# A change to a kernel

A Trainium2 kernel in raw Bass. Each change is traced through the code before it is run; then its result is given, and at the end why.

## The inputs

The reference program's inputs, by name, type and shape:

~~~text
x: float32 [32, 64, 128]
ctx_1024: float32 [32, 1601, 128]
mask_BxS2_bk0: bool [32, 1601]
L0_xattn_ln_x_g: float32 [128]
L0_xattn_ln_x_b: float32 [128]
L0_xattn_ln_l_g: float32 [128]
L0_xattn_ln_l_b: float32 [128]
L0_xattn_Wq: float32 [128, 1024]
L0_xattn_Wkv: float32 [128, 2048]
L0_xattn_Wout: float32 [1024, 128]
L0_xattn_ln_o_g: float32 [128]
L0_xattn_ln_o_b: float32 [128]
L0_attn_Wq: float32 [128, 128]
L0_attn_bq: float32 [128]
L0_attn_Wk: float32 [128, 128]
L0_attn_bk: float32 [128]
L0_attn_Wv: float32 [128, 128]
L0_attn_bv: float32 [128]
L0_attn_Wo: float32 [128, 128]
L0_attn_bo: float32 [128]
L0_attn_slopes: float32 [16]
L0_ffn_clip_x: float32 [1]
L0_ffn_clip_down: float32 [1]
L0_ffn_w_gate: float32 [352, 128]
L0_ffn_w_up: float32 [352, 128]
L0_ffn_w_down: float32 [128, 352]
~~~

## The kernel

This version passes the check below. Parts that the changes do not touch are left out, as marked.

~~~python
from contextlib import ExitStack
import numpy as np
import concourse.bass as bass
from concourse import mybir
F32 = mybir.dt.float32
F16 = mybir.dt.float16
BF16 = mybir.dt.bfloat16
U8 = mybir.dt.uint8
I32 = mybir.dt.int32
ALU = mybir.AluOpType
ACT = mybir.ActivationFunctionType
AX = mybir.AxisListType
B, M, N, D, H, E = 32, 64, 1601, 128, 16, 64
HQ = H * M
PAIRS = B // 2
P = 128
HALF = HQ // 2
LAG = 2
RING = 4
SRING = 2
EPS = 1e-5
AH, AE = 16, 8
FF = 352
FC = [(0, 128), (128, 128), (256, 96)]
TOK = B * M
MAGIC = 12582912.0
QMAX = 127.0
NEG16, NEG32 = -60000.0, -1e30
LATE = dict(scales=4, round=[5, 6], awT=8, fwT=[9, 10], fwdT=11, wdrow=12)
class Plan:
    def __init__(self, first, at):
# ... lines 32 to 37 left out
        self.CTX_DMAS = 3 if self.PAIRED else 2
        self.LAT = 1 if self.PAIRED else 2
        self.steps = []
        for tile in range(self.TILES):
            self.steps += [(tile, None)] if self.PAIRED and tile < 2 else [(tile, 0), (tile, 1)]
        self.STEPS = len(self.steps)
# ... lines 44 to 49 left out
        self.at = at
        self.POOL_LO = [t for t in range(self.STEPS) if t not in at["DVE_LO"]]
    def rows(self, t):
        tile, half = self.steps[t]
        return P if half is None or tile > 1 else (M, self.TAIL)[tile]
    def chunk(self, tile):
        return self.CH - 1 if tile == 1 else tile - 2
    def row_jobs(self, t):
        return [m for m, step in enumerate(self.at["T"]) if step == t]
    def query_jobs(self, t):
        return [j for j, step in enumerate(self.at["Q"]) if step == t]
    def max_jobs(self, t):
        j0 = self.JOB_MAX + sum(u for w, u in self.at["MAX"].items() if w < t)
        return range(j0, j0 + self.at["MAX"].get(t, 0))
WHOLE = Plan(0, dict(
    STATS={14: (0, 5), 15: (5, 9), 16: (9, 13)}, AGGR=17, RSTD=18, XHAT=20, MASK=21,
    T=[0, 1, 2, 3], Q=[4, 5, 6, 7], XT=8, XLO={9: (0, 3), 10: (3, 6), 11: (6, 9), 12: (9, 11), 13: (11, 13)},
    MAX={**{t: 3 for t in range(11, 21)}, 21: 2}, MT=23,
    DVE_LO=[4, 5, 6, 7], RDEN=8, UN=12,
    PROJ=[14, 15, 16, 17], M0=19, P0=19, X1=21, M1=22, P1=23, XH=24, XHT=25, XHT_OUT=26, QKV=27, QKV_OUT=28,
    VBLK=29, KEXP=[30, 31], SC=[34, 36], ALIBI=[35, 37], EXP=40, PT=[41, 43], PT_OUT=[42, 44],
    PV=45, CX=47, CXT=48, CXT_OUT=49, WO=50, X2=51, P2=51, XF=53))
WINDOW = Plan(N - 448, dict(
    STATS={4: (0, 4)}, AGGR=4, RSTD=5, XHAT=6, MASK=6,
    T=[0], Q=[0, 1, 1, 2], XT=2, XLO={3: (0, 4)}, MAX={2: 1, 3: 2, 4: 2, 5: 3}, MT=5,
    DVE_LO=[1, 7], RDEN=3, UN=6,
    PROJ=[8, 9], M0=10, P0=10, X1=11, M1=11, P1=12, XH=13, XHT=14, XHT_OUT=14, QKV=15, QKV_OUT=15,
    VBLK=16, KEXP=[16, 17], SC=[18, 20], ALIBI=[19, 21], EXP=22, PT=[23, 24], PT_OUT=[23, 24],
    PV=25, CX=26, CXT=27, CXT_OUT=27, WO=28, X2=29, P2=30, XF=31))
def program(nc, x, ctx, mask, lnx_g, lnx_b, lnl_g, lnl_b, wq, wkv, wout, lno_g, lno_b,
            a_wq, a_bq, a_wk, a_bk, a_wv, a_bv, a_wo, a_bo, slopes, clip_x, clip_d, w_gate, w_up, w_down, out):
    es = ExitStack()
    with es:
        sb = lambda name, shape, dt: es.enter_context(nc.sbuf_tensor(name, shape, dt))
        def happened(value):
            return not isinstance(value, int) or value > 0
        s_a_hi = es.enter_context(nc.semaphore("a_hi"))
        s_amax_ready = es.enter_context(nc.semaphore("amax_ready"))
        s_consts = es.enter_context(nc.semaphore("consts"))
        s_ctx_moments = es.enter_context(nc.semaphore("ctx_moments"))
        s_ctx_rstd = es.enter_context(nc.semaphore("ctx_rstd"))
        s_ctx_ve = es.enter_context(nc.semaphore("ctx_ve"))
        s_cxT_ready = es.enter_context(nc.semaphore("cxT_ready"))
        s_cx_ready = es.enter_context(nc.semaphore("cx_ready"))
        s_den_loaded = es.enter_context(nc.semaphore("den_loaded"))
        s_den_stored = es.enter_context(nc.semaphore("den_stored"))
        s_diag_ready = es.enter_context(nc.semaphore("diag_ready"))
        s_down_made = es.enter_context(nc.semaphore("down_made"))
        s_dsum_ready = es.enter_context(nc.semaphore("dsum_ready"))
        s_den_col = es.enter_context(nc.semaphore("den_col"))
        s_lnT_loaded = es.enter_context(nc.semaphore("lnT_loaded"))
        s_early_max = es.enter_context(nc.semaphore("early_max"))
        s_early_top = es.enter_context(nc.semaphore("early_top"))
        s_early_ready = es.enter_context(nc.semaphore("early_ready"))
        s_dve_link = es.enter_context(nc.semaphore("dve_link"))
        s_ff_jobs = es.enter_context(nc.semaphore("ff_jobs"))
        s_fwq_ready = es.enter_context(nc.semaphore("fwq_ready"))
        s_gate_made = es.enter_context(nc.semaphore("gate_made"))
        s_h_ready = es.enter_context(nc.semaphore("h_ready"))
        s_h_rounded = es.enter_context(nc.semaphore("h_rounded"))
        s_hmax_row = es.enter_context(nc.semaphore("hmax_row"))
        s_hmax_one = es.enter_context(nc.semaphore("hmax_one"))
        s_hgmax_ready = es.enter_context(nc.semaphore("hgmax_ready"))
        s_hmax_ready = es.enter_context(nc.semaphore("hmax_ready"))
        s_hq_ready = es.enter_context(nc.semaphore("hq_ready"))
        s_hscale_ready = es.enter_context(nc.semaphore("hscale_ready"))
        s_ident = es.enter_context(nc.semaphore("ident"))
        s_ident_cast = es.enter_context(nc.semaphore("ident_cast"))
        s_in_aw = es.enter_context(nc.semaphore("in_aw"))
        s_in_fw = es.enter_context(nc.semaphore("in_fw"))
        s_in_lat = es.enter_context(nc.semaphore("in_lat"))
        s_in_small = es.enter_context(nc.semaphore("in_small"))
        s_in_wq = es.enter_context(nc.semaphore("in_wq"))
        s_in_wkv = es.enter_context(nc.semaphore("in_wkv"))
        s_in_wout = es.enter_context(nc.semaphore("in_wout"))
        s_in_rows = es.enter_context(nc.semaphore("in_rows"))
        s_maps_ready = es.enter_context(nc.semaphore("maps_ready"))
        s_late_made = es.enter_context(nc.semaphore("late_made"))
        s_late_act = es.enter_context(nc.semaphore("late_act"))
        s_late_dve = es.enter_context(nc.semaphore("late_dve"))
        s_jobs_made = es.enter_context(nc.semaphore("jobs_made"))
        s_jobs_taken = es.enter_context(nc.semaphore("jobs_taken"))
        s_kexp_ready = es.enter_context(nc.semaphore("kexp_ready"))
        s_lat_loaded = es.enter_context(nc.semaphore("lat_loaded"))
        s_lat_moments = es.enter_context(nc.semaphore("lat_moments"))
        s_lat_rstd = es.enter_context(nc.semaphore("lat_rstd"))
        s_lat_stored = es.enter_context(nc.semaphore("lat_stored"))
        s_lat_ve = es.enter_context(nc.semaphore("lat_ve"))
        s_lhat_ready = es.enter_context(nc.semaphore("lhat_ready"))
        s_lnT_ready = es.enter_context(nc.semaphore("lnT_ready"))
        s_lt_ready = es.enter_context(nc.semaphore("lt_ready"))
        s_mask32_ready = es.enter_context(nc.semaphore("mask32_ready"))
        s_mask_col = es.enter_context(nc.semaphore("mask_col"))
        s_maskbias_ready = es.enter_context(nc.semaphore("maskbias_ready"))
        s_negm_ready = es.enter_context(nc.semaphore("negm_ready"))
        s_out_stored = es.enter_context(nc.semaphore("out_stored"))
        s_pT_ready = es.enter_context(nc.semaphore("pT_ready"))
        s_pair_done = es.enter_context(nc.semaphore("pair_done"))
        s_moments_a = es.enter_context(nc.semaphore("moments_a"))
        s_moments_b = es.enter_context(nc.semaphore("moments_b"))
        s_rstd_a = es.enter_context(nc.semaphore("rstd_a"))
        s_rstd_b = es.enter_context(nc.semaphore("rstd_b"))
        s_ve_a = es.enter_context(nc.semaphore("ve_a"))
        s_ve_b = es.enter_context(nc.semaphore("ve_b"))
        s_pool_c = es.enter_context(nc.semaphore("pool_c"))
        s_probs_hi_ready = es.enter_context(nc.semaphore("probs_hi_ready"))
        s_probs_lo_dve = es.enter_context(nc.semaphore("probs_lo_dve"))
        s_probs_lo_pool = es.enter_context(nc.semaphore("probs_lo_pool"))
        s_probs_ready = es.enter_context(nc.semaphore("probs_ready"))
        s_qk_hi = es.enter_context(nc.semaphore("qk_hi"))
        s_qk_ready = es.enter_context(nc.semaphore("qk_ready"))
        s_raw_zero = es.enter_context(nc.semaphore("raw_zero"))
        s_rden_ready = es.enter_context(nc.semaphore("rden_ready"))
        s_scores_ready = es.enter_context(nc.semaphore("scores_ready"))
        s_sden_ready = es.enter_context(nc.semaphore("sden_ready"))
        s_attn_a = es.enter_context(nc.semaphore("attn_a"))
        s_attn_b = es.enter_context(nc.semaphore("attn_b"))
        s_self_scores = es.enter_context(nc.semaphore("self_scores"))
        s_setup_act = es.enter_context(nc.semaphore("setup_act"))
        s_setup_dve = es.enter_context(nc.semaphore("setup_dve"))
        s_setup_made = es.enter_context(nc.semaphore("setup_made"))
        s_sgu_ready = es.enter_context(nc.semaphore("sgu_ready"))
        s_shift_loaded = es.enter_context(nc.semaphore("shift_loaded"))
        s_sig_e = es.enter_context(nc.semaphore("sig_e"))
        s_silu_ready = es.enter_context(nc.semaphore("silu_ready"))
        s_smax_ready = es.enter_context(nc.semaphore("smax_ready"))
        s_sprobs_ready = es.enter_context(nc.semaphore("sprobs_ready"))
        s_x1_link = es.enter_context(nc.semaphore("x1_link"))
        s_xf_ready = es.enter_context(nc.semaphore("xf_ready"))
        s_tsc_shifted = es.enter_context(nc.semaphore("tsc_shifted"))
        s_uc_copied = es.enter_context(nc.semaphore("uc_copied"))
        s_ul_copied = es.enter_context(nc.semaphore("ul_copied"))
        s_un_ready = es.enter_context(nc.semaphore("un_ready"))
        s_up_made = es.enter_context(nc.semaphore("up_made"))
        s_values_done = es.enter_context(nc.semaphore("values_done"))
        s_vblk_ready = es.enter_context(nc.semaphore("vblk_ready"))
        s_x1_ready = es.enter_context(nc.semaphore("x1_ready"))
        s_x2_ready = es.enter_context(nc.semaphore("x2_ready"))
        s_x_loaded = es.enter_context(nc.semaphore("x_loaded"))
        s_xhT_ready = es.enter_context(nc.semaphore("xhT_ready"))
        s_xh_ready = es.enter_context(nc.semaphore("xh_ready"))
        s_xhat_ready = es.enter_context(nc.semaphore("xhat_ready"))
        s_xmax_row = es.enter_context(nc.semaphore("xmax_row"))
        s_xmax_one = es.enter_context(nc.semaphore("xmax_one"))
        s_xmax_ready = es.enter_context(nc.semaphore("xmax_ready"))
        s_xqT_ready = es.enter_context(nc.semaphore("xqT_ready"))
        s_xq_ready = es.enter_context(nc.semaphore("xq_ready"))
        s_xt_hi_ready = es.enter_context(nc.semaphore("xt_hi_ready"))
        s_xtT_hi = es.enter_context(nc.semaphore("xtT_hi"))
        s_xt_lo_ready = es.enter_context(nc.semaphore("xt_lo_ready"))
        s_y_ready = es.enter_context(nc.semaphore("y_ready"))
        s_ctx_loaded = [es.enter_context(nc.semaphore(f"ctx_loaded{k}")) for k in range(2)]
        lnT_dram = nc.dram_tensor("lnT_dram", [2, D, TOK], F16).ap()
        ltT_dram = nc.dram_tensor("ltT_dram", [2, D, TOK], F16).ap()
        lt_dram = nc.dram_tensor("lt_dram", [TOK, 2, D], F16).ap()
        den_dram = nc.dram_tensor("den_dram", [2, HQ], F32).ap()
# ... lines 206 to 222 left out
        lnT = sb("lnT", [P, 2, M], F16)
        ltT = sb("ltT", [P, 2, 2, M], F16)
        lt = sb("lt", [P, 2, 2, D], F16)
        st = sb("st", [P, WHOLE.CH, 6], F32)
        mv = sb("mv", [P, WHOLE.CH, 2], F32)
# ... lines 228 to 237 left out
        def words(at, *shape):
            n = int(np.prod(shape))
            v = arena[:, at:at + n]
            if len(shape) == 2:
                v = v.rearrange("p (a b) -> p a b", a=shape[0])
            if len(shape) == 3:
                v = v.rearrange("p (a b c) -> p a b c", a=shape[0], b=shape[1])
            return v
# ... lines 246 to 331 left out
        bank = [es.enter_context(nc.psum_tensor(f"bank{k}", [P, 512], F32)) for k in range(8)]
        ubank, sbank, jbank, abank = bank[0:2], bank[2:4], bank[4:6], bank[6:8]
        SETUP = ([("wq", 0), ("wq", 1), ("early", 0)] + [("wk", k) for k in range(4)] + [("A", k) for k in range(8)]
                 + [("wv", k) for k in range(4)] + [("B", k) for k in range(8)]
                 + [("lnT", k) for k in range(4)] + [("mask", WINDOW), ("mask", WHOLE)] + [("ltT", k) for k in range(4)])
        LAST = {"wq": "act", "wk": "act", "wv": "act", "B": "act", "ltT": "act",
                "early": "dve", "A": "dve", "mask": "dve", "lnT": "dve"}
        def setup_done(kind, k):
            q = SETUP.index((kind, k))
            who = LAST[kind]
            return {"act": s_setup_act, "dve": s_setup_dve}[who], sum(LAST[j] == who for j, _ in SETUP[:q + 1])
        def setup_bank(kind, k):
            return bank[SETUP.index((kind, k)) % 8]
        def setup_made(kind, k):
            return SETUP.index((kind, k)) + 1
        def head_of(hg, c):
            return 2 * (4 * (hg // 2) + c) + hg % 2
        def heads_of(t, k):
            cl, hg = divmod(k, 4)
            return t[:, cl, 8 * (hg // 2) + hg % 2:8 * (hg // 2) + 8:2, :]
        by_head = lambda bk: bk[:, :].rearrange("p (h d) -> p h d", h=4)
        SETUP_ACT = sum(LAST[j] == "act" for j, _ in SETUP)
        SETUP_DVE = sum(LAST[j] == "dve" for j, _ in SETUP)
        def rest_done(plan, b, t, back):
            t -= back
            if t < 0:
                b, t = b - 1, t + plan.STEPS
            if t in plan.at["DVE_LO"]:
                return s_probs_lo_dve, b * len(plan.at["DVE_LO"]) + plan.at["DVE_LO"].index(t) + 1
            return s_probs_lo_pool, b * len(plan.POOL_LO) + plan.POOL_LO.index(t) + 1
        def slot_of(plan, k, t):
            return (k * plan.STEPS + t) % RING
        def background(plan, i, since, s, tail):
            for back in range(2):
                if since > back:
                    tail(plan, i - 1 - back, s + back * 2 * plan.STEPS)
        def drain_pairs(plan, tail):
            for s in range(4 * plan.STEPS):
                if s < 2 * plan.STEPS:
                    tail(plan, PAIRS - 1, s)
                    tail(plan, PAIRS - 2, s + 2 * plan.STEPS)
                else:
                    tail(plan, PAIRS - 1, s)
        block = es.enter_context(nc.Block())
        @block.sync
        def _(sp):
            def load_ctx(plan, b, par):
                mid = plan.FIRST + plan.FULL * P
                sp.dma_start(raw[:, par, 0:plan.FULL, :], ctx[bass.ds(b, 1), plan.FIRST:mid, :].rearrange("o (p c) d -> (o p) c d", c=plan.FULL)).then_inc(s_ctx_loaded[par], 16)
                for half in range(2 if plan.PAIRED else 1):
                    sp.dma_start(raw[M * half:M * half + plan.TAIL, par, plan.FULL, :], ctx[bass.ds(b, 1), mid:N, :].rearrange("o p d -> (o p) d")).then_inc(s_ctx_loaded[par], 16)
            def load_queries(n):
                sp.dma_start(lnT[:, :, :], lnT_dram[:, :, bass.ds(n * M, M)].rearrange("s d q -> d s q")).then_inc(s_lnT_loaded, 16)
            def load_latents(n, par):
                cols_of = bass.ds(n * M, M)
                sp.dma_start(ltT[:, par, :, :], ltT_dram[:, :, cols_of].rearrange("s d q -> d s q")).then_inc(s_lat_loaded, 16)
                for half in range(2):
                    sp.dma_start(lt[M * half:M * half + M, par, :, :], lt_dram[cols_of, :, :]).then_inc(s_lat_loaded, 16)
            def load_rows(plan, n, par):
                sp.wait_ge(s_jobs_made, n * plan.JOBS + plan.JOB_MT)
                sp.dma_start(xtT_h[127:128, par, 0:plan.CH * P], onesrow[:, 0:plan.CH * P]).then_inc(s_shift_loaded, 16)
                sp.wait_ge(s_jobs_taken, n * plan.JOBS + plan.JOBS)
                sp.dma_start(mrow[0:1, :], mT[:, :]).then_inc(s_shift_loaded, 16)
                sp.dma_start(qkc_h[127:128, par, :], mT[:, :]).then_inc(s_shift_loaded, 16)
            def den_rows(b, par):
                sp.wait_ge(s_ul_copied, 2 * b + 2)
                sp.wait_ge(s_uc_copied, 2 * b + 2)
                if happened(b):
                    sp.wait_ge(s_rden_ready, b)
                sp.dma_start(dcol[:, 0, :], u_c[127:128, :]).then_inc(s_den_col, 16)
                sp.dma_start(dcol[:, 1, :], u_l[127:128, par, :]).then_inc(s_den_col, 16)
            def rden_rows(b, par):
                sp.wait_ge(s_rden_ready, b + 1)
                sp.dma_start(den_dram[par, :].rearrange("(p c) -> p c", p=P), rcol[:, :]).then_inc(s_den_stored, 16)
                sp.wait_ge(s_den_stored, 16 * b + 16)
                if happened(b):
                    sp.wait_ge(s_un_ready, b)
                sp.dma_start(rdenb, den_dram[par, :].partition_broadcast(P)).then_inc(s_den_loaded, 16)
            def load_x(p):
                if happened(p):
                    sp.wait_ge(s_x1_ready, p)
                sp.dma_start(xpair[:, :], x[bass.ds(p * 2, 2), :, :].rearrange("b q d -> (b q) d")).then_inc(s_x_loaded, 16)
            sp.dma_start(lat, x.rearrange("(a b) q d -> (b q) a d", b=2)).then_inc(s_in_lat, 16)
            sp.dma_start(wq_sb, wq).then_inc(s_in_wq, 16)
            sp.dma_start(wkv_sb, wkv).then_inc(s_in_wkv, 16)
            sp.dma_start(wout_sb, wout.rearrange("(c p) n -> p c n", p=P)).then_inc(s_in_wout, 16)
            for k, w in (("go", lno_g), ("bo", lno_b), ("abo", a_bo), ("abv", a_bv)):
                sp.dma_start(rows[k][:, :], w.partition_broadcast(P)).then_inc(s_in_rows, 16)
            for k, w in (("bq", a_bq), ("bk", a_bk)):
                sp.dma_start(cols[k][:, :], w.rearrange("(p o) -> p o", o=1)).then_inc(s_in_rows, 16)
            sp.dma_start(slope_row[:, :], slopes.partition_broadcast(P)).then_inc(s_in_rows, 16)
            sp.dma_start(clip_row[:, 0:1], clip_x.partition_broadcast(P)).then_inc(s_in_rows, 16)
            sp.dma_start(clip_row[:, 1:2], clip_d.partition_broadcast(P)).then_inc(s_in_rows, 16)
            def attention(plan):
                sp.wait_ge(s_raw_zero, 1)
                load_ctx(plan, 0, 0)
                load_ctx(plan, 1, 1)
                sp.wait_ge(s_lt_ready, 2)
                sp.dma_start(lt_dram[:, 0, :].rearrange("(a p) d -> p a d", p=P), lt_hi).then_inc(s_lat_stored, 16)
                sp.dma_start(lt_dram[:, 1, :].rearrange("(a p) d -> p a d", p=P), lt_lo).then_inc(s_lat_stored, 16)
                sp.wait_ge(s_lnT_ready, 2)
                sp.dma_start(lnT[:, :, :], lnT_all[:, :, 0:M]).then_inc(s_lnT_loaded, 16)
                sp.wait_ge(s_lnT_ready, 8)
                sp.dma_start(lnT_dram.rearrange("s d q -> d s q"), lnT_all).then_inc(s_lat_stored, 16)
                stored, count = setup_done("ltT", 3)
                sp.wait_ge(stored, count)
                sp.dma_start(ltT_dram.rearrange("s d q -> d s q"), ltT_all).then_inc(s_lat_stored, 16)
                sp.wait_ge(s_lat_stored, 64)
                load_latents(0, 0)
                sp.wait_ge(s_consts, 1)
                sp.wait_ge(s_jobs_made, plan.JOB_Q + 4)
                load_queries(1)
                load_rows(plan, 0, 0)
                sp.wait_ge(s_setup_act, SETUP_ACT)
                sp.wait_ge(s_setup_dve, SETUP_DVE)
                for k, w in enumerate((a_wq, a_wk, a_wv, a_wo)):
                    sp.dma_start(aw[:, k, :], w).then_inc(s_in_aw, 16)
                for g, w in enumerate((w_gate, w_up)):
                    sp.dma_start(fw[:, g, 0:2, :], w[0:256, :].rearrange("(c p) n -> p c n", p=P)).then_inc(s_in_fw, 16)
                    sp.dma_start(fw[0:96, g, 2, :], w[256:FF, :]).then_inc(s_in_fw, 16)
                sp.dma_start(fwd, w_down).then_inc(s_in_fw, 16)
                def body(i, since, last):
                    for k in range(2):
                        b, par = i * 2 + k, k
                        more = not (last and k == 1)
                        if more:
                            sp.wait_ge(s_scores_ready, b * plan.STEPS + 1)
                            load_latents(b + 1, 1 - par)
                        if not last:
                            sp.wait_ge(s_xt_lo_ready, b + 1)
                            load_ctx(plan, b + 2, par)
                        if since or k == 1:
                            den_rows(b - 1, 1 - par)
                        if not last:
                            sp.wait_ge(s_jobs_made, (b + 1) * plan.JOBS + plan.JOB_Q + 4)
                            load_queries(b + 2)
                        if since or k == 1:
                            rden_rows(b - 1, 1 - par)
                        if since and k == 0:
                            load_x(i - 1)
                        if more:
                            load_rows(plan, b + 1, 1 - par)
                body(0, 0, False)
                body(1, 1, False)
                with sp.Fori(2, PAIRS - 1) as i:
                    body(i, 2, False)
                body(PAIRS - 1, 2, True)
                den_rows(B - 1, 1)
                rden_rows(B - 1, 1)
                load_x(PAIRS - 1)
            sp.wait_ge(s_early_ready, 1)
            with sp.If(sp.value_load(early_flag[0:1, 0:1], min_val=0, max_val=1) == 0):
                attention(WINDOW)
            with sp.Else():
                attention(WHOLE)
            for j in range(4):
                sp.wait_ge(s_y_ready, j + 1)
                sp.dma_start(out[8 * j:8 * j + 8, :, :].rearrange("(a b) q d -> (b q) a d", b=2),
                             yout[:, j, :].rearrange("p (a d) -> p a d", a=4)).then_inc(s_out_stored, 16)
            sp.wait_ge(s_out_stored, 64)
        @block.gpsimd
        def _(pool):
            g = nc.gpsimd
            for plan in (WHOLE, WINDOW):
                op = g.memset(raw[:, :, plan.FULL, :], 0.0)
            op.then_inc(s_raw_zero, 1)
            g.memset(ident[:, :], 0.0).then_inc(s_pool_c, 1)
            g.memset(ones[:, :], 1.0)
            g.memset(bmask_tmp[:, :], 1.0)
            g.memset(nhalf[:, :], -0.5).then_inc(s_pool_c, 1)
            pool.wait_ge(s_pool_c, 2)
            g.affine_select(out=ident[:, :], in_=ident[:, :], pattern=[[-1, P]], compare_op=ALU.not_equal,
                            fill=1.0, base=0, channel_multiplier=1).then_inc(s_ident, 1)
            g.affine_select(out=blockmask[:, :], in_=bmask_tmp[:, :], pattern=[[-AE, AH]], compare_op=ALU.is_ge,
                            fill=0.0, base=0, channel_multiplier=1).then_inc(s_pool_c, 1)
            pool.wait_ge(s_pool_c, 3)
            g.affine_select(out=blockmask[:, :], in_=blockmask[:, :], pattern=[[AE, AH]], compare_op=ALU.is_ge,
                            fill=0.0, base=AE - 1, channel_multiplier=-1).then_inc(s_pool_c, 1)
            g.iota(dist[:, :], pattern=[[1, M]], base=0, channel_multiplier=-1, allow_small_or_imprecise_dtypes=True)
# ... lines 511 to 529 left out
            def ahead(plan, n, par, t):
                at, CH = plan.at, plan.CH
                if t == at["RSTD"]:
                    pool.wait_ge(s_ctx_moments, n + 1)
                    g.tensor_tensor(ve[:, 0:CH], mv[:, 0:CH, 1], epsrow[:, 0:CH], ALU.add).then_inc(s_ctx_ve, 1)
                    pool.wait_ge(s_ctx_ve, n + 1)
                    g.tensor_tensor(rstd[:, 0:CH], ve[:, 0:CH], nhalf[:, 0:CH], ALU.pow).then_inc(s_ctx_rstd, 1)
                if t == at["MASK"]:
                    pool.wait_ge(s_xhat_ready, n + 1)
                    g.tensor_copy(raw[:, par, 0:CH, 127:128], mask_row[plan][:, bass.ds(n, 1), :].rearrange("p o c -> p c o")).then_inc(s_mask_col, 1)
            def prep(plan, n, par, t):
                at, CH = plan.at, plan.CH
                if t == at["XT"]:
                    g.tensor_copy(maskbias[:, par, 0:CH], mask_bias[plan][:, bass.ds(n, 1), :].rearrange("p o c -> p (o c)")).then_inc(s_maskbias_ready, 1)
                if t in at["XLO"]:
                    c0, c1 = at["XLO"][t]
                    pool.wait_ge(s_xt_hi_ready, n + 1)
                    op = g.tensor_tensor(xt_l[:, par, c0:c1, 0:127], raw[:, par, c0:c1, 0:127], xt_h[:, par, c0:c1, 0:127], ALU.subtract)
                    if c1 == CH:
                        op.then_inc(s_xt_lo_ready, 1)
            def rest(plan, i, k, t):
                if t in plan.at["DVE_LO"]:
                    return
                gg, r, slot = (i * 2 + k) * plan.STEPS + t, plan.rows(t), slot_of(plan, k, t)
                pool.wait_ge(s_probs_hi_ready, gg + 1)
                g.tensor_tensor(p_l[0:r, slot, :], p32[0:r, slot, :], p_h[0:r, slot, :], ALU.subtract).then_inc(s_probs_lo_pool, 1)
# ... lines 556 to 575 left out
            def attention(plan):
                for t in range(plan.STEPS):
                    ahead(plan, 0, 0, t)
                for t in range(plan.STEPS):
                    prep(plan, 0, 0, t)
                    ahead(plan, 1, 1, t)
                def body(i, since, last):
                    for s in range(2 * plan.STEPS):
                        k, t = divmod(s, plan.STEPS)
                        rest(plan, i, k, t)
                        if not (last and k == 1):
                            prep(plan, i * 2 + k + 1, 1 - k, t)
                        if not last:
                            ahead(plan, i * 2 + k + 2, k, t)
                        background(plan, i, since, s, tail)
# ... lines 591 to 602 left out
        def _(act):
# ... lines 604 to 611 left out
            for kind, k in SETUP:
# ... lines 613 to 618 left out
                if kind == "lnT":
                    act.wait_ge(s_setup_dve, setup_done(kind, k)[1])
                    a.activation(lnT_all[:, 0, 512 * k:512 * k + 512], lnT32[:, k % 2, :], ACT.Copy).then_inc(s_lnT_ready, 1)
                if kind == "ltT":
                    act.wait_ge(s_setup_made, setup_made(kind, k))
                    a.activation(ltT_all[:, k // 2, 1024 * (k % 2):1024 * (k % 2) + 1024], bk[:, :].bitcast(F16), ACT.Copy).then_inc(s_setup_act, 1)
# ... lines 625 to 630 left out
            def late_weights(s):
                if s == 1:
                    act.wait_ge(s_in_rows, 9 * 16)
                    a.activation(sig[:, :], clip_row[:, :], ACT.Exp, scale=-1.0).then_inc(s_sig_e, 1)
                if s == LATE["awT"]:
                    act.wait_ge(s_late_made, 1)
                    a.activation(awT[:, :, :].rearrange("p k d -> p (k d)"), abank[0][:, :], ACT.Copy).then_inc(s_late_act, 1)
            def prep(plan, n, par, t):
# ... lines 639 to 643 left out
                for j in plan.query_jobs(t):
# ... lines 645 to 648 left out
                    else:
                        if j == 2 and happened(n):
                            act.wait_ge(s_scores_ready, (n - 1) * plan.STEPS + plan.LAT)
                        a.activation(qkl_h[:, col], jbank[(plan.JOB_Q + j) % 2][:, :], ACT.Copy).then_inc(s_qk_hi, 1)
            def probs(plan, i, k, t):
                b = i * 2 + k
                gg, tile, r, slot = b * plan.STEPS + t, plan.steps[t][0], plan.rows(t), slot_of(plan, k, t)
                act.wait_ge(s_scores_ready, gg + 1)
                formed, count = rest_done(plan, b, t, RING)
                if happened(count):
                    act.wait_ge(formed, count)
                if t == plan.LAT:
                    act.wait_ge(s_maskbias_ready, b + 1)
                bias = zrow[0:r, :] if tile == 0 else maskbias[0:r, k, plan.chunk(tile):plan.chunk(tile) + 1]
                a.activation(p32[0:r, slot, :], sbank[t % SRING][0:r, :], ACT.Exp, bias=bias).then_inc(s_probs_ready, 1)
            def heads(plan, i, k, t):
                gg, r, slot = (i * 2 + k) * plan.STEPS + t, plan.rows(t), slot_of(plan, k, t)
                act.wait_ge(s_probs_ready, gg + 1)
                if happened(gg - RING + 1):
                    act.wait_ge(s_values_done, gg - RING + 1)
                a.activation(p_h[0:r, slot, :], p32[0:r, slot, :], ACT.Copy).then_inc(s_probs_hi_ready, 1)
            def copy_context_part(plan, b, h):
                act.wait_ge(s_values_done, b * plan.STEPS + plan.STEPS - 1 + h)
                if happened(b):
                    act.wait_ge(s_un_ready, b)
                a.activation(u_c[:, HALF * h:HALF * h + HALF], ubank[h][:, :], ACT.Copy).then_inc(s_uc_copied, 1)
            def copy_latents_part(plan, b, k, h):
                act.wait_ge(s_values_done, b * plan.STEPS + min(h + 1, plan.LAT))
                if happened(b - 1):
                    act.wait_ge(s_un_ready, b - 1)
                a.activation(u_l[:, k, HALF * h:HALF * h + HALF], ubank[h][:, :], ACT.Copy).then_inc(s_ul_copied, 1)
# ... lines 680 to 701 left out
            def attention(plan):
                for t in range(plan.STEPS):
                    prep(plan, 0, 0, t)
                def body(i, since, last):
                    for s in range(2 * plan.STEPS):
                        k, t = divmod(s, plan.STEPS)
# ... lines 708 to 712 left out
                        for h in range(2):
                            if t == LAG + min(h, plan.LAT - 1):
                                copy_latents_part(plan, b, k, h)
                        if not (last and k == 1):
                            prep(plan, b + 1, 1 - k, t)
                        background(plan, i, since, s, tail)
                        if not since:
                            late_weights(s)
                body(0, 0, False)
# ... lines 722 to 753 left out
        def _(pe):
# ... lines 755 to 758 left out
            for q, (kind, k) in enumerate(SETUP):
# ... lines 760 to 784 left out
                if kind == "lnT":
                    pe.wait_ge(s_lhat_ready, 2)
                    for c in range(4):
                        op = nc.tensor.transpose(bk[:, c * P:c * P + P], lat[:, 4 * k + c, :], ident[:, :])
                if kind == "ltT":
                    pe.wait_ge(s_lt_ready, 2)
                    for c in range(8):
# ... lines 792 to 804 left out
                            op = mm(bk[:, c * P:c * P + P], wvF[cl][rws, h // 2, :], wout_sb[rws, h // 2, :], start=True, stop=True)
                op.then_inc(s_setup_made, 1)
            pe.wait_ge(s_setup_act, SETUP_ACT)
            pe.wait_ge(s_setup_dve, SETUP_DVE)
            def late_weights(s):
                if s == LATE["awT"]:
                    pe.wait_ge(s_in_aw, 64)
                    for c in range(4):
                        op = nc.tensor.transpose(abank[0][:, c * P:c * P + P], aw[:, c, :], ident[:, :])
                    op.then_inc(s_late_made, 1)
                if s in LATE["fwT"]:
                    k = LATE["fwT"].index(s)
                    pe.wait_ge(s_fwq_ready, 1)
                    if k == 1:
                        pe.wait_ge(s_late_act, 1)
                    for c, (f0, n) in enumerate(FC):
                        op = nc.tensor.transpose(abank[1 - k][:, :].bitcast(BF16)[:, f0:f0 + n], fwq[0:n, k, c, :], identb[0:n, 0:n])
                    op.then_inc(s_late_made, 1)
                if s == LATE["fwdT"]:
                    pe.wait_ge(s_late_dve, 1)
                    for c, (f0, n) in enumerate(FC):
                        op = nc.tensor.transpose(abank[1][0:n, :].bitcast(BF16)[:, c * P:c * P + P], fwdq[:, f0:f0 + n], identb[:, :])
                    op.then_inc(s_late_made, 1)
                if s == LATE["wdrow"]:
                    pe.wait_ge(s_late_dve, 2)
                    pe.wait_ge(s_diag_ready, 1)
                    mm(abank[0][:, 0:D], ones[:, :], diag, start=True, stop=True).then_inc(s_late_made, 1)
            def job(plan, n, par, j):
                bk, JOBS = jbank[j % 2], plan.JOBS
                before = n * JOBS if j == 0 else n * JOBS + j - 1
                if happened(before):
                    pe.wait_ge(s_jobs_taken, before)
                if j < plan.JOB_Q:
                    if j == 0:
                        pe.wait_ge(s_mask_col, n + 1)
                    for c in range(4 * j, min(4 * j + 4, plan.CH)):
                        op = nc.tensor.transpose(bk[:, (c - 4 * j) * P:(c - 4 * j) * P + P], raw[:, par, c, :], ident[:, :])
                elif j < plan.JOB_MAX:
                    if j == plan.JOB_Q:
                        pe.wait_ge(s_lnT_loaded, 16 * n + 16)
                    cl, hf = divmod(j - plan.JOB_Q, 2)
                    for h in range(8):
                        col, hh = slice(h * M, h * M + M), 8 * hf + h
                        mm(bk[:, col], a_h[:, cl, hh, :], lnT[:, 0, :], start=True, stop=False)
                        mm(bk[:, col], a_h[:, cl, hh, :], lnT[:, 1, :], start=False, stop=False)
                        op = mm(bk[:, col], a_l[:, cl, hh, :], lnT[:, 0, :], start=False, stop=True)
                elif j < plan.JOB_MT:
                    hq_tile, part = divmod(j - plan.JOB_MAX, plan.PARTS)
                    if j == plan.JOB_MAX:
                        pe.wait_ge(s_qk_hi, 4 * n + 4)
                        pe.wait_ge(s_jobs_taken, n * JOBS + plan.JOB_MAX)
                        pe.wait_ge(s_lat_loaded, 48 * n + 48)
                    col = slice(hq_tile * P, hq_tile * P + P)
                    if part < plan.PARTS - 1:
                        op = mm(bk[:, :], qkc_h[:, par, col], xtT_h[:, par, 512 * part:512 * part + 512], start=True, stop=True)
                    else:
                        rest = plan.KEYS - 512 * part
                        mm(bk[:, 0:rest], qkc_h[:, par, col], xtT_h[:, par, 512 * part:plan.KEYS], start=True, stop=True)
                        op = mm(bk[:, rest:rest + M], qkl_h[:, col], ltT[:, par, 0, :], start=True, stop=True)
                else:
                    pe.wait_ge(s_negm_ready, n + 1)
                    op = nc.tensor.transpose(bk[0:8, 0:P], negm[:, :], ident[:, :])
                op.then_inc(s_jobs_made, 1)
            def prep(plan, n, par, t):
                at = plan.at
                for m in plan.row_jobs(t):
                    job(plan, n, par, plan.JOB_T + m)
                for j in plan.query_jobs(t):
                    job(plan, n, par, plan.JOB_Q + j)
                for j in plan.max_jobs(t):
                    job(plan, n, par, j)
                if t == at["MT"]:
                    job(plan, n, par, plan.JOB_MT)
            def scores(plan, i, k, t):
                b = i * 2 + k
                gg, (tile, half) = b * plan.STEPS + t, plan.steps[t]
                bk = sbank[t % SRING]
                if t == 0:
                    pe.wait_ge(s_jobs_taken, b * plan.JOBS + plan.JOBS)
                    pe.wait_ge(s_shift_loaded, 48 * b + 48)
                if happened(gg - SRING + 1):
                    pe.wait_ge(s_probs_ready, gg - SRING + 1)
                r = M if half is None else plan.rows(t)
                parts = [(bk[r * hf:r * hf + r, :] if half is None else bk[0:r, :], slice(HALF * hf, HALF * hf + HALF))
                         for hf in ((0, 1) if half is None else (half,))]
                if tile == 0:
                    keys_h, keys_l, q_h, q_l = ltT[:, k, 0, :], ltT[:, k, 1, :], qkl_h, qkl_l
                else:
                    at = slice(plan.chunk(tile) * P, plan.chunk(tile) * P + r)
                    keys_h, keys_l, q_h, q_l = xtT_h[:, k, at], xtT_l[:, k, at], qkc_h[:, k, :], qkc_l[:, k, :]
                for dst, col in parts:
                    op = mm(dst, keys_h, q_h[:, col], start=True, stop=False)
                for dst, col in parts:
                    op = mm(dst, keys_h, q_l[:, col], start=False, stop=False)
                for dst, col in parts:
                    op = mm(dst, keys_l, q_h[:, col], start=False, stop=tile > 0)
                if tile == 0:
                    for dst, col in parts:
                        op = mm(dst, onesrow[0:1, 0:r], mrow[0:1, col], start=False, stop=True)
                op.then_inc(s_scores_ready, 1)
            def values(plan, b, k, t):
                tile, half = plan.steps[t]
                slot = slot_of(plan, k, t)
                formed, count = rest_done(plan, b, t, 0)
                pe.wait_ge(formed, count)
                halves = (0, 1) if half is None else (half,)
                if tile == 0 and happened(2 * b - 1 + max(halves)):
                    pe.wait_ge(s_uc_copied, 2 * b - 1 + max(halves))
                if tile == 1:
                    pe.wait_ge(s_ul_copied, 2 * b + max(halves) + 1)
                    pe.wait_ge(s_xt_lo_ready, b + 1)
                r = M if half is None else plan.rows(t)
                parts = [(ubank[hf], slice(r * hf, r * hf + r) if half is None else slice(0, r)) for hf in halves]
                c = plan.chunk(tile)
                v_h, v_l = (lt[:, k, 0, :], lt[:, k, 1, :]) if tile == 0 else (xt_h[:, k, c, :], xt_l[:, k, c, :])
                for bk, at in parts:
                    mm(bk[:, :], v_h[at, :], p_h[at, slot, :], start=tile < 2, stop=False)
                for bk, at in parts:
                    mm(bk[:, :], v_l[at, :], p_h[at, slot, :], start=False, stop=False)
                for bk, at in parts:
                    op = mm(bk[:, :], v_h[at, :], p_l[at, slot, :], start=False, stop=tile in (0, plan.TILES - 1))
                op.then_inc(s_values_done, 1)
            def tail(plan, p, s):
                at = plan.at
# ... lines 929 to 943 left out
                if s == at["QKV"]:
# ... lines 945 to 947 left out
                    for k in range(2):
                        for half in range(2):
                            op = mm(abank[0][64 * half:64 * half + 64, (2 + k) * P:(3 + k) * P], xhT[:, k * M:k * M + M], awT[:, 2, :], start=True, stop=True)
                    op.then_inc(s_attn_a, 1)
                if s in at["SC"]:
# ... lines 953 to 984 left out
            def attention(plan):
                for t in range(plan.STEPS):
                    prep(plan, 0, 0, t)
                def body(i, since, last):
                    for s in range(2 * plan.STEPS):
                        k, t = divmod(s, plan.STEPS)
# ... lines 991 to 994 left out
                        elif since or k == 1:
                            values(plan, b - 1, 1 - k, t - LAG + plan.STEPS)
                        if not (last and k == 1):
                            prep(plan, b + 1, 1 - k, t)
                        background(plan, i, since, s, tail)
                        if not since:
                            late_weights(s)
                body(0, 0, False)
# ... lines 1003 to 1049 left out
        def _(dve):
            v = nc.vector
            def link(op):
                link.count += 1
                op.then_inc(s_dve_link, 1)
                dve.wait_ge(s_dve_link, link.count)
            link.count = 0
            dve.wait_ge(s_in_lat, 16)
            def lat_moments():
                for c in range(PAIRS):
                    op = v.bn_stats(sst[:, c, :], lat[:, c, :])
                link(op)
                for c in range(PAIRS):
                    op = v.bn_aggr(smv[:, c, :], sst[:, c, :])
                op.then_inc(s_lat_moments, 1)
            def lat_centred():
                for c in range(PAIRS):
                    op = v.tensor_scalar(lat[:, c, :], lat[:, c, :], smv[:, c, 0:1], srs[:, c:c + 1], ALU.subtract, ALU.mult)
                return op
# ... lines 1069 to 1121 left out
            def round8(dst, src, inv, rws, tmp):
                link(v.tensor_scalar(tmp, src, inv, MAGIC, ALU.mult, ALU.add))
                link(v.tensor_scalar(tmp, tmp, MAGIC, QMAX, ALU.subtract, ALU.min))
                return v.tensor_scalar(dst, tmp, -QMAX - 1.0, None, ALU.max)
# ... lines 1126 to 1184 left out
            def prep(plan, n, par, t):
# ... lines 1186 to 1191 left out
                if t == at["XT"]:
                    dve.wait_ge(s_xhat_ready, n + 1)
                    if happened((n - 1) * plan.STEPS):
                        dve.wait_ge(s_values_done, (n - 1) * plan.STEPS)
                    v.tensor_copy(xt_h[:, par, 0:CH, 0:127], raw[:, par, 0:CH, 0:127]).then_inc(s_xt_hi_ready, 1)
                for j in plan.query_jobs(t):
# ... lines 1198 to 1218 left out
            def ctx_count(plan, n, par):
                return (n - par) * 8 * plan.CTX_DMAS + 16 * plan.CTX_DMAS
            def rest(plan, i, k, t):
                if t in plan.at["DVE_LO"]:
                    gg, r, slot = (i * 2 + k) * plan.STEPS + t, plan.rows(t), slot_of(plan, k, t)
                    dve.wait_ge(s_probs_hi_ready, gg + 1)
                    v.tensor_tensor(p_l[0:r, slot, :], p32[0:r, slot, :], p_h[0:r, slot, :], ALU.subtract).then_inc(s_probs_lo_dve, 1)
# ... lines 1226 to 1241 left out
            def moments(src, r):
                v.bn_stats(sst[:, r, :], src)
                dve.drain()
                return v.bn_aggr(smv[:, r, :], sst[:, r, :])
            def centred(dst, src, r):
                return v.tensor_scalar(dst, src, smv[:, r, 0:1], srs[:, r:r + 1], ALU.subtract, ALU.mult)
            def tail(plan, p, s):
# ... lines 1249 to 1268 left out
                if s == at["VBLK"]:
                    v.tensor_tensor(x1b[:, :], x1[:, :], rows["abo"][:, :], ALU.add)
                    dve.wait_ge(s_qk_ready, p + 1)
                    for half in range(2):
                        rws = slice(64 * half, 64 * half + 64)
                        for k in range(2):
                            src = abank[0][rws, (2 + k) * P:(3 + k) * P].rearrange("p (a b e) -> p a b e", b=2, e=AE)[:, :, half, :]
                            bias = rows["abv"][rws, :].rearrange("p (a b e) -> p a b e", b=2, e=AE)[:, :, half, :]
                            op = v.tensor_tensor(vblk[rws, k, :, 9 * half:9 * half + AE], src, bias, ALU.add)
                    op.then_inc(s_vblk_ready, 1)
                if s in at["ALIBI"]:
# ... lines 1280 to 1307 left out
            def attention(plan):
                for t in range(plan.STEPS):
                    ahead(plan, 0, 0, t)
                for t in range(plan.STEPS):
                    prep(plan, 0, 0, t)
                    ahead(plan, 1, 1, t)
                def body(i, since, last):
                    for s in range(2 * plan.STEPS):
                        k, t = divmod(s, plan.STEPS)
                        b = i * 2 + k
                        rest(plan, i, k, t)
                        if not (last and k == 1):
                            prep(plan, b + 1, 1 - k, t)
                        if not last:
                            ahead(plan, b + 2, k, t)
                        if k == 1:
# ... lines 1324 to 1326 left out
                        background(plan, i, since, s, tail)
                        if not since:
                            late_weights(s)
                body(0, 0, False)
# ... lines 1331 to 1386 left out
_INS = ["x", "ctx_1024", "mask_BxS2_bk0", "L0_xattn_ln_x_g", "L0_xattn_ln_x_b", "L0_xattn_ln_l_g", "L0_xattn_ln_l_b",
# ... lines 1388 to 1390 left out
def kernel(**inputs):
    import concourse.bacc as bacc
    from concourse.bass_utils import run_bass_kernel_spmd
    nc = bacc.Bacc("TRN2", target_bir_lowering=False, num_devices=1)
    arrays, args = {}, []
    for name in _INS:
        a = np.ascontiguousarray(inputs[name])
        arrays[f"in_{name}"] = a
        args.append(nc.dram_tensor(f"in_{name}", a.shape, mybir.dt.from_np(a.dtype), kind="ExternalInput").ap())
    out = nc.dram_tensor("out", (B, M, D), F32, kind="ExternalOutput").ap()
    program(nc, *args, out)
    return run_bass_kernel_spmd(nc, [arrays], core_ids=[0]).results[0]["out"]
~~~

## The check

Each version is built for the chip and then run in the instruction-level simulator with its race detector on. The run must end, and the outputs must be finite and agree with the reference within bounds. A version can fail by a data race, a semaphore race, a deadlock, NaN or inf, wrong values, a read of memory that it has not written, or a refusal by the build. The simulator fills memory that was never written with NaN and refuses most reads of bytes that still belong to an earlier tile.

## Change 1, to the kernel above

~~~diff
--- before.py
+++ after.py
@@ -438,6 +438,7 @@
                 sp.dma_start(ltT_dram.rearrange("s d q -> d s q"), ltT_all).then_inc(s_lat_stored, 16)
                 sp.wait_ge(s_lat_stored, 64)
                 load_latents(0, 0)
+                load_latents(1, 1)
                 sp.wait_ge(s_consts, 1)
                 sp.wait_ge(s_jobs_made, plan.JOB_Q + 4)
                 load_queries(1)
@@ -454,9 +455,9 @@
                     for k in range(2):
                         b, par = i * 2 + k, k
                         more = not (last and k == 1)
-                        if more:
-                            sp.wait_ge(s_scores_ready, b * plan.STEPS + 1)
-                            load_latents(b + 1, 1 - par)
+                        if not last:
+                            sp.wait_ge(s_values_done, b * plan.STEPS + plan.LAT)
+                            load_latents(b + 2, par)
                         if not last:
                             sp.wait_ge(s_xt_lo_ready, b + 1)
                             load_ctx(plan, b + 2, par)
~~~

### Trace

1. The hunks, in order.
 - Hunk 1, in sync's `attention`: adds `load_latents(1, 1)` directly after `load_latents(0, 0)`. It writes `ltT[:, 1]` and `lt[.., 1]` and adds three increments of 16 to `s_lat_loaded`.
 - Hunk 2, in `body`: the guard `more` becomes `not last`; the wait `s_scores_ready >= b*STEPS+1` becomes `s_values_done >= b*STEPS+LAT`; the load becomes `load_latents(b + 2, par)` instead of `(b + 1, 1 - par)`.

2. Is every latent block still loaded, once, into the right slot? Blocks 0 and 1 come from the prologue. Body 0 loads 2 (slot 0) and 3 (slot 1), a middle body i loads 2i+2 and 2i+3, and body 14 loads 30 and 31. Body 15 has `last` true and loads none. That makes 32 loads, with b in slot b mod 2. Readers use `ltT[:, k, ...]`, `lt[:, k, ...]` and `ltT[:, par, 0, :]`, the same parity. `more` is still used by `load_rows`. Coverage is sound.

3. Does the load of b+2 overwrite slot par while b is still being read? Three readers are printed: the max job (`qkl_h[:, col], ltT[:, par, 0, :]`), `scores` at tile 0, and `values` at tile 0. `s_values_done` is incremented once per step on `values`' last matmul. In WINDOW, LAT=1 and tile 0 is the single step `(0, None)`; in WHOLE, LAT=2 and tile 0 is steps 0 and 1. Thus b*STEPS+LAT covers exactly tile 0's values. Matmuls complete in program order according to the Trainium skill, and `values` of a step depends on its scores through the exponentials and the low halves. Block b's max jobs precede scores b through `s_jobs_taken, b * plan.JOBS + plan.JOBS`. The overwrite is ordered.

4. Can the later wait stall SP in a cycle? At body b, values(b, 0) needs scores b, which need `s_shift_loaded, 48 * b + 48`; those rows were issued in the previous trip. Before it, PE issues values(b-1) and prep(b+1) for the first steps. The query jobs there need `lnT` block b+1, which `load_queries(b + 2)` of the previous trip has issued. The denominator rows of b-1 now follow the wait, but RDEN is step 3 in WINDOW and 8 in WHOLE, while values reaches LAT at PE step 2 and 3. UN is later, at 6 and 12. `s_uc_copied` for b-1 needs only `s_un_ready` b-1, served by earlier rows. Parts of the loops are left out; the printed lines show no cycle.

5. What does the reader's wait prove? The only printed one is `pe.wait_ge(s_lat_loaded, 48 * n + 48)` at `JOB_MAX`. Each load posts three 16s to that one semaphore. For n=0 the threshold is 48. After hunk 1, six DMAs may be outstanding at once, for up to 96, because SP does not wait between the two calls.

6. Could issue order on SP make the first 48 belong to load 0? The Trainium skill says completion is not FIFO per issuing engine, and that two in-flight DMAs sharing one semaphore can let a wait pass before the earlier one has landed. Example: load 0's `ltT` transfer gives 16, one `lt` half gives 16, and early engine completions of load 1's `ltT` fill the count for load 0's other `lt` half. The sum is 48 while load 0's other `lt` half is still arriving. Or early engine completions of load 1's three help the count reach 48 with part of `ltT[:, 0]` unwritten. The wait can be met by different increments.

7. Did the old code have this? Old load 1 waited for `s_scores_ready >= 1`. PE makes that increment in program order after prep(0), whose first max job waits for 48. So load 0 was complete before load 1 was issued. Removing that wait removed the ordering.

8. Does it recur in steady state? Load b+2 is issued after values_done b*STEPS+LAT. In WINDOW that is `values` at step 2, which the body places before `prep` at step 2, where `MAX={2: 1, ...}` meets the wait for 48(b+1)+48. In WHOLE, values reach LAT at step 3 while MAX starts at 11. So load b+2 can start before PE meets its `s_lat_loaded` wait for load b+1, and the ambiguity could recur unless another wait shows load b+1 complete first. Every trip with a b+2 load has this order. By contrast `s_ctx_loaded[par]` is split by parity for its two blocks in flight.

9. Weighing. Coverage, the overwrite and progress close in steps 2 to 4. The shared `s_lat_loaded` does not. It is structural, present at the first wait at 48 on either plan, and is an ambiguity of which increments meet the wait. The unordered read of `ltT`/`lt` is its consequence, so a data race ranks second. The forecast is a semaphore race on `s_lat_loaded`.

Verdict before the run: it fails with a semaphore race (chance of passing: 4 in 100).

### Result

The version failed with a semaphore race.

~~~text
SemaphoreRace: PE (I-5084) waits for semaphore $147 lat_loaded >= 48, which can be met by SP (I-94) (incremented it to 16), SP (I-95) (incremented it to 32), SP (I-96) (incremented it to 48) and also by SP (I-97) (incremented it to 64), SP (I-98) (incremented it to 80), SP (I-99) (incremented it to 96): on hardware the wait may pass after either.
~~~

## Trying a fix

Steps 5 and 6 found it: SP I-94 to I-96, likely load 0, and I-97 to I-99, likely load 1, all feed `lat_loaded`, so PE I-5084's `>= 48` is ambiguous. The patch uses one semaphore and count per parity, keeping both loads early.

~~~diff
--- before.py
+++ after.py
@@ -131,5 +131,5 @@
         s_jobs_taken = es.enter_context(nc.semaphore("jobs_taken"))
         s_kexp_ready = es.enter_context(nc.semaphore("kexp_ready"))
-        s_lat_loaded = es.enter_context(nc.semaphore("lat_loaded"))
+        s_lat_loaded = [es.enter_context(nc.semaphore(f"lat_loaded{k}")) for k in range(2)]
         s_lat_moments = es.enter_context(nc.semaphore("lat_moments"))
         s_lat_rstd = es.enter_context(nc.semaphore("lat_rstd"))
@@ -385,7 +385,7 @@
             def load_latents(n, par):
                 cols_of = bass.ds(n * M, M)
-                sp.dma_start(ltT[:, par, :, :], ltT_dram[:, :, cols_of].rearrange("s d q -> d s q")).then_inc(s_lat_loaded, 16)
+                sp.dma_start(ltT[:, par, :, :], ltT_dram[:, :, cols_of].rearrange("s d q -> d s q")).then_inc(s_lat_loaded[par], 16)
                 for half in range(2):
-                    sp.dma_start(lt[M * half:M * half + M, par, :, :], lt_dram[cols_of, :, :]).then_inc(s_lat_loaded, 16)
+                    sp.dma_start(lt[M * half:M * half + M, par, :, :], lt_dram[cols_of, :, :]).then_inc(s_lat_loaded[par], 16)
             def load_rows(plan, n, par):
                 sp.wait_ge(s_jobs_made, n * plan.JOBS + plan.JOB_MT)
@@ -855,5 +855,5 @@
                         pe.wait_ge(s_qk_hi, 4 * n + 4)
                         pe.wait_ge(s_jobs_taken, n * JOBS + plan.JOB_MAX)
-                        pe.wait_ge(s_lat_loaded, 48 * n + 48)
+                        pe.wait_ge(s_lat_loaded[par], (n - par) * 24 + 48)
                     col = slice(hq_tile * P, hq_tile * P + P)
                     if part < plan.PARTS - 1:
~~~

Each parity receives 48 per block, and `(n - par) * 24 + 48` gives 48, 48, 96, 96. Load b+2 follows `s_values_done` for b, hence PE's wait for b on that semaphore. The new costs are one more semaphore and the risk of an unprinted use of the old name. In bodies that load, the existing `s_xt_lo_ready` wait already preceded the denominator rows, so a new cycle is unlikely. Passing is likely. Chance of passing: 90 in 100.

The patched version passed the check.

The run confirms the patch in the simulator; no chip ran it. It cures the fault: each parity's count now comes from that parity's loads, and both early loads stay, at the price of one more semaphore. The feared unprinted use of the old name did not show. The `s_xt_lo_ready` wait is met by work that comes before the trip in which `values` of b runs, so its place says little about a cycle through the new wait; that argument is the one in step 4. Naming I-94 to I-96 load 0 and I-97 to I-99 load 1 is read from issue order and marked likely. No hunk was tested alone.

## Why change 1 failed

The deciding rule is in the Trainium skill's DMA page: completion is not FIFO per issuing engine, and two DMAs in flight on one semaphore can let a wait pass early. Before the change, `sp.wait_ge(s_scores_ready, b * plan.STEPS + 1)` ordered each later load after PE's wait for the earlier one. A chip would be exposed as well: PE could read `ltT` or `lt` before it landed. That is not run.

The trace in hindsight. The forecast was right. Steps 5 to 7 decided it, and they hold. Step 4 says that `s_uc_copied` for b-1 "needs only" `s_un_ready`, which is not exact: `copy_context_part` also waits for `s_values_done` of b-1. PE issues those last `values` before `values` of b, so no cycle follows. Step 8's count of steps holds, but the message shows only the first loads' counts, so it does not itself confirm the fault in later trips. Step 4 leaned partly on left-out loop lines; the patched version keeps the change's SP waits and its run ended, which settles that doubt for the plan that ran, in the simulator only. The data race ranked second has the same cause, and the patched version's run reported none.

To carry over. When a prefetch is moved earlier so that loads of two buffers are in flight together, check whether they share a completion semaphore, and whether the removed wait was what kept the earlier load's count separate; if so, give each buffer its own semaphore and threshold, with each further load on it ordered after the wait for the one before, or keep a wait that orders the later load after the earlier load's wait or its completion.
